# A change to a kernel

A Trainium2 kernel in raw Bass. Each change is traced through the code before it is run; then its result is given, and at the end why.

## The inputs

The reference program's inputs, by name, type and shape:

~~~text
x: float32 [6250, 512]
src: int32 [100000]
dst: int32 [100000]
L0_gnn_eps: float32 []
L0_gnn_W1: float32 [512, 1024]
L0_gnn_b1: float32 [1024]
L0_gnn_g1: float32 [1024]
L0_gnn_be1: float32 [1024]
L0_gnn_W2: float32 [1024, 512]
L0_gnn_b2: float32 [512]
L0_gnn_g2: float32 [512]
L0_gnn_be2: float32 [512]
L1_gnn_W: float32 [512, 512]
L1_gnn_b: float32 [512]
L1_gnn_gamma: float32 [512]
L1_gnn_beta: float32 [512]
~~~

## The kernel

This version passes the check below. Parts that the changes do not touch are left out, as marked.

~~~python
import concourse.bass as bass
from concourse import mybir
from contextlib import ExitStack
F32 = mybir.dt.float32
F32R = mybir.dt.float32r
BF16 = mybir.dt.bfloat16
I16 = mybir.dt.int16
I32 = mybir.dt.int32
ALU = mybir.AluOpType
ACT = mybir.ActivationFunctionType
AX = mybir.AxisListType
BN_EPS = 1e-05
# ... lines 13 to 17 left out
        self.NT = max(k for k in range(1, P + 1) if n % (2 * k) == 0 and (n // (2 * k)) % 2 == 1)
        self.TILES = n // self.NT
        self.PAIRS = self.TILES // 2
        self.W = 2 * self.NT
        self.STEP_TILES = max(k for k in range(1, 6) if self.TILES % k == 0)
        self.CHUNKS = -(-e // P)
        mean = e / self.TILES
        self.WINDOW = -int(-(mean + 3.5 * mean**0.5 + P - 1) // P)
# ... lines 26 to 35 left out
        self.SPLIT = (8, 4)
# ... lines 37 to 52 left out
def sprayed(count):
    most = count // 16 * 16
    return [part for part in ((0, most), (most, count)) if part[0] < part[1]]
# ... lines 56 to 65 left out
class Setup:
    def __init__(self, nc, z, m, sem, at, room):
        self.nc, self.z, self.m = nc, z, m
        T, R = z.TILES, z.ROW_BLOCKS
# ... lines 70 to 94 left out
        self.first = sb("first", [1, T + 2])
# ... lines 96 to 105 left out
        half = P * (R - R // 2)
# ... lines 107 to 136 left out
    def sync(self, sp):
        z, m = self.z, self.m
        R = z.ROW_BLOCKS
# ... lines 140 to 148 left out
        for out, edges, after, landed in ((self.dst_rows, m.dst_d, 0, self.dst_in), (self.src_rows, m.src_d, 0, self.src_in),
                                          (self.next_rows, m.dst_d, 1, self.next_in)):
# ... lines 151 to 173 left out
    def gpsimd(self, pool):
        nc, z, m = self.nc, self.z, self.m
        T, R = z.TILES, z.ROW_BLOCKS
# ... lines 177 to 195 left out
    def tensor(self, pe):
        nc, z, m = self.nc, self.z, self.m
        T, R = z.TILES, z.ROW_BLOCKS
        def turn(out, rows, b):
            at = b * P if b * P < self.HALF else b * P - self.HALF
            return nc.tensor.transpose(out[b * P >= self.HALF][:, at:at + P], rows[:, b, :], m.ident[:])
# ... lines 202 to 227 left out
        for n, (a, b) in enumerate(((0, self.need_cut), (self.need_cut, z.CHUNKS))):
            last = nc.tensor.matmul(m.bank(4 + n)[0:1, 0:b - a], self.weight_column[:], self.at_least[:, a:b],
# ... lines 230 to 234 left out
    def vector(self, dve):
        nc, z, m = self.nc, self.z, self.m
        T, R = z.TILES, z.ROW_BLOCKS
# ... lines 238 to 242 left out
        first, flags = self.first, self.flags
# ... lines 244 to 308 left out
        for S, table in zip(z.SLOTS, m.need):
# ... lines 310 to 317 left out
                nc.vector.tensor_copy(ends[:, 1:, whole:], by_block[:, :, S - 1:S])
        dve.wait_ge(self.eps_landed, 16)
        link(nc.vector.tensor_scalar(m.self_weight[:], self.eps_in[:], 1.0, None, ALU.add))
# ... lines 321 to 327 stand in the diff
    WHOLE_AT = [p for p in range(WINDOW) if p not in SPLIT_AT]
    USES = z.PAIRS * z.ALL_GROUPS
    S = z.SLOTS[layer]
    BLOCKS, PART = z.CHUNKS // S, z.CHUNKS % S
# ... lines 332 to 334 left out
    PER_TILE = WINDOW // 2
# ... lines 336 to 338 left out
    table = m.x_d if layer == 0 else m.x1_d
# ... lines 340 to 342 left out
    PIECES = KM * 2 * z.KD // PIECE
    PIECE_AT = {14 + n * 22 // 15 if layer == 0 else 16 + n: n for n in range(PIECES)}
    assert len(PIECE_AT) == PIECES and max(PIECE_AT) <= 2 * WINDOW
    EARLY = 3 if layer == 0 else 2
    assert EARLY <= SPLIT
    with ExitStack() as ctx:
        sb = lambda name, shape, dt=F32: ctx.enter_context(nc.sbuf_tensor(f"{name}_{layer}", shape, dt))
        sem = PhaseSemaphores(nc, ctx, f"gather{layer}")
# ... lines 351 to 359 left out
        rows_hi, rows_lo = sb("rows_hi", [P, SPLIT, z.D], F32R), sb("rows_lo", [P, SPLIT, z.D], F32R)
# ... lines 361 to 363 left out
        sums = [sb(f"sums{h}", [z.NT, z.D]) for h in range(2)]
# ... lines 365 to 372 left out
        landed = sem("landed")
        part_in = two("part_in")
# ... lines 375 to 383 stand in the diff
        counts_zeroed = sem("counts_zeroed")
# ... lines 385 to 394 stand in the diff
        ended = sem("ended")
        lone_done = sem("lone_done")
# ... lines 397 to 405 left out
        PRODUCT_BANKS = 3 if layer == 0 else 2
        def prod_ps(o):
            return m.bank((4, 5, 7)[o % PRODUCT_BANKS])[:, 0:2 * z.W]
        def tiles(i, h):
            return 2 * i + h
# ... lines 411 to 428 left out
        with nc.Block(name=f"gather{layer}") as block:
            @block.sync
            def _(sp):
# ... lines 432 to 452 left out
                for n in range(2):
                    sp.wait_ge(part_in[n], sp.snap(16 * z.PARTS // 2 * rounds + 16))
                    nc.sync.sem_inc(ended, 1)
                if layer == 0:
                    for q in range(2):
                        load_part(1, q)
                    for n in range(2):
                        sp.wait_ge(part_in[n], sp.snap(16 * z.PARTS // 2 * rounds + 32))
                        nc.sync.sem_inc(ended, 1)
                if layer == 1:
# ... lines 463 to 470 stand in the diff
            @block.gpsimd
            def _(pool):
# ... lines 473 to 476 left out
                def gather(c):
                    nc.gpsimd.indirect_dma_start(
                        slot(c % S), None, table, bass.IndirectOffsetOnAxis(ap=index_of(c), axis=0)
# ... lines 480 to 499 left out
                if layer == 0:
# ... lines 501 to 504 left out
                    nc.gpsimd.sem_inc(waited, 1)
                for c in range(EARLY_SLOTS, S):
                    gather(c)
                rounds = pool.value_load(m.rounds, min_val=1, max_val=z.PAIRS)
                begin = pool.alloc_register(f"pool_begin{layer}")
                pool.reg_mov(begin, 1)
                with pool.Fori(0, rounds) as r:
                    with pool.If_eq(begin, 0):
                        gather_block(r, 0)
                    for b in range(1, BLOCKS + (PART > 0)):
                        gather_block(r, b)
                    pool.reg_mov(begin, 0)
# ... lines 517 to 523 stand in the diff
                before = dve.alloc_register(f"dve_before{layer}")
                dve.reg_mov(before, 0)
                nc.vector.memset(m.bank(1), 0.0).then_inc(agg_zeroed, 1)
                nc.vector.memset(sums[1][:], 0.0).then_inc(own_in[1], OWN_PARTS)
                nc.vector.memset(sums[0][:], 0.0).then_inc(sums_done[0], 1)
                dve.wait_ge(agg_zeroed, 1)
                def low_weight(n, from_, hi, lo):
                    dve.wait_ge(weights_hi, n)
                    nc.vector.tensor_tensor(flat(lo), from_, flat(hi).bitcast(F32), ALU.subtract
                                            ).then_inc(weights_lo, 1)
                def selection(v, h, tile, first):
                    dve.wait_ge(used, tile_done_before(v, h))
                    base = m.tile_bases[:, bass.ds(tile + 1, 1)]
                    nc.vector.tensor_scalar(local[h][:, 0:WINDOW - 1], m.dst_t[:, bass.ds(first, WINDOW - 1)], base, None,
                                            ALU.subtract).then_inc(local_done[h], 1)
# ... lines 539 to 542 left out
                    nc.vector.tensor_tensor(select_r[h][:], m.column_ps[:, None, :].broadcast_to([P, SPLIT, z.NT]),
                                            split_local.broadcast_to([P, SPLIT, z.NT]), ALU.is_equal
                                            ).then_inc(select_done[h], 1)
# ... lines 546 to 548 left out
                    rest = WINDOW - 2 * SPLIT
                    nc.vector.tensor_tensor(select[h][:, SPLIT:, :], m.column_ps[:, None, :].broadcast_to([P, rest, z.NT]),
                                            local[h][:, 2 * SPLIT:, None].broadcast_to([P, rest, z.NT]), ALU.is_equal
                                            ).then_inc(select_done[h], 1)
                def counts(v, h):
                    dve.wait_ge(select_done[h], 2 * v + 2)
                    with nc.allow_low_precision(reason="counts up to WINDOW are exact in bfloat16"):
                        nc.vector.tensor_reduce(edge_count[:, 0, :],
# ... lines 557 to 571 stand in the diff
                        nc.vector.tensor_scalar(lone[h][:], count_ps[0:z.NT, bass.ds(tile, 1)], 0.0, None,
                                                ALU.is_equal).then_inc(lone_done, 1)
                        dve.wait_ge(lone_done, 2 * reads + (2 if h == 0 else 1))
# ... lines 575 to 599 stand in the diff
                if layer == 1:
                    nc.vector.tensor_copy(m.column_ps, m.column[:, 0:z.NT]).then_inc(agg_zeroed, 1)
# ... lines 602 to 604 left out
                if layer == 0:
                    dve.wait_ge(weights_hi, 1)
                    for n in range(W_PARTS):
                        at = slice(n * z.D, (n + 1) * z.D)
                        nc.vector.tensor_tensor(flat(m.w1_lo[:])[:, at], m.weight_in[:, at],
                                                flat(m.w1_hi[:])[:, at].bitcast(F32), ALU.subtract).then_inc(weights_lo, 1)
                else:
# ... lines 612 to 683 stand in the diff
                dve.wait_ge(last_stats, KM)
                nc.vector.bn_aggr(bn_tmp[:, KM - 1, 0:2], stats[:, KM - 1, :])
# ... lines 686 to 694 stand in the diff
                per_pair = pe.value_load(m.per_pair, min_val=0, max_val=z.CHUNKS)
                last_place = pe.value_load(m.last_place, min_val=WINDOW - 2, max_val=WINDOW - 1)
                def agg(h):
                    return m.bank(h)[0:z.NT, :]
# ... lines 699 to 725 stand in the diff
                            place = last_place if p + 1 == WINDOW else p
                            if p > SPLIT_AT[-1] and (n % 2 == 0 or layer == 0):
                                after = p if layer == 0 else p + 1
                                pe.wait_ge(landed, begin + (last_place if after + 1 == WINDOW else after))
                            whole = nc.tensor.matmul(agg(h), select[h][:, WHOLE_AT.index(p), :], of_chunk(pe, first, place),
                                                     start=False, stop=n + 1 == WINDOW, skip_group_check=True)
# ... lines 732 to 742 stand in the diff
                    for k in range(z.KD):
                        for h in range(2):
                            at = (k % (z.KD // 2)) * z.W + h * z.NT
                            last = nc.tensor.transpose(turn_ps[:, k // (z.KD // 2), at:at + z.NT],
# ... lines 747 to 760 stand in the diff
                        else:
                            out, moving = prod_ps(o)[:, 0:z.W], sumsT_hi[:, k, :]
# ... lines 763 to 769 stand in the diff
                        for o in range(z.KD):
                            last = nc.tensor.transpose(m.bank(2 + k)[:, o * P:(o + 1) * P],
                                                       w3_in[:, o * z.D + k * P:o * z.D + (k + 1) * P], m.ident[:])
                    last.then_inc(weight_turned, 1)
                    pe.wait_ge(weights_lo, 1)
                    nc.tensor.matmul(count_ps[0:z.NT, 0:z.TILES], m.zeros[:, 0:z.NT], m.ones[:],
                                     start=True, stop=False, skip_group_check=True).then_inc(counts_zeroed, 1)
                cleared = pe.alloc_register(f"pe_cleared{layer}")
                with pe.Fori(0, z.PAIRS) as i:
                    pe.wait_ge(sums_done[0], i * groups + 1)
                    clear(agg(0)[:, 0:1])
# ... lines 781 to 797 stand in the diff
            @block.scalar
            def _(act):
                if layer == 0:
                    for n in range(2):
                        nc.scalar.sem_inc(m.hidden_stored[n], 16)
# ... lines 803 to 805 left out
                    act.wait_ge(setup.control_ready, 1)
                groups = act.value_load(m.groups, min_val=1, max_val=z.ALL_GROUPS)
# ... lines 808 to 849 stand in the diff
                        act.dma_start(m.weight_in[:, k * z.D:(k + 1) * z.D], m.w2_d[k * P:(k + 1) * P, :]
                                      ).then_inc(weights_in, 16)
# ... lines 852 to 856 left out
                    nc.scalar.activation(flat(m.w3_hi[:]), flat(w3_ps), ACT.Copy).then_inc(weights_hi, 1)
                first0, begin0 = act.alloc_register(f"act_first{layer}"), act.alloc_register(f"act_begin{layer}")
# ... lines 859 to 923 stand in the diff
        dve.wait_ge(act_sem, 1)
        nc.vector.reciprocal(scale[:], tmp[:, :, 2]).then_inc(dve_sem, 1)
# ... lines 926 to 928 left out
        nc.vector.tensor_tensor(bias[:], tmp[:, :, 0], scale[:], ALU.mult).then_inc(dve_sem, 1)
        dve.wait_ge(dve_sem, 4)
        nc.vector.tensor_tensor(bias[:], beta, bias[:], ALU.subtract).then_inc(dve_sem, 1)
    if act is not None:
        act.wait_ge(dve_sem, 1)
        nc.scalar.activation(tmp[:, :, 2], tmp[:, :, 1], ACT.Sqrt, bias=m.bn_eps[:, 0:1]).then_inc(act_sem, 1)
        act.wait_ge(dve_sem, 5)
def hidden_phase(nc, z, m):
    KK = z.KH // 2
    UNITS = 1 + z.PAIRS // 2
    assert z.PAIRS % 4 == 1 and z.KD == 4
    with ExitStack() as ctx:
        sb = lambda name, shape, dt=F32: ctx.enter_context(nc.sbuf_tensor(name, shape, dt))
        sem = PhaseSemaphores(nc, ctx, "hidden")
# ... lines 943 to 946 left out
        scale, bias = sb("scale1", [P, z.KH]), sb("bias1", [P, z.KH])
        loaded = two("loaded")
        rectified = two("rectified")
        hi_done = two("hi_done")
        lo_done = two("lo_done")
        used = sem("used")
        product_done = sem("product_done")
        out_done = sem("out_done")
        product_out = two("product_out")
# ... lines 956 to 963 left out
        with nc.Block(name="hidden") as block:
# ... lines 965 to 982 left out
            def _(act):
# ... lines 984 to 986 left out
                def rectify(u, f):
                    act.wait_ge(loaded[f], 16 * u)
                    for k in range(KK):
                        last = nc.scalar.activation(act_f[f][:, :, k, :], act_f[f][:, :, k, :], ACT.Relu,
                                                    scale=scale[:, f * KK + k:f * KK + k + 1],
                                                    bias=bias[:, f * KK + k:f * KK + k + 1])
                    last.then_inc(rectified[f], 1)
                def high_part(u, f):
                    act.wait_ge(rectified[f], u + 1)
                    if f == 0:
                        act.wait_ge(used, u)
                    else:
                        act.wait_ge(product_done, z.KD * u)
                    nc.scalar.activation(act_hi[f][:], act_f[f][:], ACT.Copy).then_inc(hi_done[f], 1)
                def first(f):
                    for k in range(KK + 1):
                        if k < KK:
                            nc.scalar.activation(m.hidden[:, f * KK + k, :], m.hidden[:, f * KK + k, :], ACT.Relu,
                                                 scale=scale[:, f * KK + k:f * KK + k + 1],
                                                 bias=bias[:, f * KK + k:f * KK + k + 1]
# ... lines 1007 to 1014 left out
                def read_out(u, b, pairs, to):
                    for o in range(z.KD):
                        act.wait_ge(product_done, z.KD * u + o + 1)
                        nc.scalar.activation(m.h2T[:, o, to], out_ps(b, o, pairs), ACT.Identity,
                                             bias=m.b2[:, o:o + 1]).then_inc(out_done, 1)
# ... lines 1020 to 1039 left out
                def low_part(u, f):
                    dve.wait_ge(hi_done[f], u + 1)
                    nc.vector.tensor_tensor(act_lo[f][:], act_f[f][:], act_hi[f][:].bitcast(F32), ALU.subtract
                                            ).then_inc(lo_done[f], 1)
# ... lines 1044 to 1052 left out
                def statistics(u, o):
                    dve.wait_ge(out_done, z.KD * u + o + 1)
                    for a in range(2):
                        pair = 2 * u - 2 + a
                        last = nc.vector.bn_stats(m.stats2[:, o, bass.ds(pair * 6, 6)],
                                                  m.h2T[:, o, bass.ds(pair * z.W, z.W)])
                    return last
# ... lines 1060 to 1111 left out
def rows_phase(nc, z, m, layer):
    featT, tmp = (m.h2T, m.bn_tmp2) if layer == 0 else (m.h3T, m.bn_tmp3)
    gamma, beta = (m.g2, m.be2) if layer == 0 else (m.g3, m.be3)
    table, out_d = (m.x_d, m.x1_d) if layer == 0 else (m.x1_d, m.out_d)
    times = 2.0 if layer == 0 else 1.0
    U = z.STEP_TILES
    STEPS = z.TILES // U
    SW = U * z.NT
    PARTS = 16 * len(sprayed(z.NT))
    BANKS = 8
    RING = 8
    N_ACT = U - 2
    LAST = STEPS - 1
    assert RING <= STEPS and z.D % 2 == 0
    with ExitStack() as ctx:
        sb = lambda name, shape, dt=F32: ctx.enter_context(nc.sbuf_tensor(f"{name}_r{layer}", shape, dt))
        sem = PhaseSemaphores(nc, ctx, f"rows{layer}")
        normed = [sb(f"normed{b}", [P, z.KD, SW]) for b in range(2)]
        AHEAD = len(m.own[layer])
# ... lines 1131 to 1139 left out
        scale, bias = sb("scale", [P, z.KD]), sb("bias", [P, z.KD])
        own_in = [m.own_ahead[layer][i] if i < AHEAD else sem(f"own_in{i}") for i in range(STEPS)]
# ... lines 1142 to 1144 left out
        turned = sem("turned")
# ... lines 1146 to 1152 left out
        stored = [sem(f"stored{i}") for i in range(STEPS)]
# ... lines 1154 to 1170 left out
                def store(i, tiles):
                    for p, q in sprayed(z.NT):
                        sp.dma_start(rows_of(out_d, i)[p:q, tiles, :], rows[i % RING][p:q, tiles, :]
                                     ).then_inc(stored[i], 16)
# ... lines 1175 to 1257 left out
                def turn(k, i, u):
                    return nc.tensor.transpose(m.bank((i * U + u) % BANKS)[0:z.NT, k * P:(k + 1) * P],
                                               normed[i % 2][:, k, :].rearrange("p (n u) -> p u n", u=U)[:, u, :], m.ident[:])
# ... lines 1261 to 1329 left out
def gnn_kernel(nc, x, src, dst, eps, w1, b1, g1, be1, w2, b2, g2, be2, w3, b3, g3, be3, out):
# ... lines 1331 to 1336 left out
    m.x1_d = nc.dram_tensor("x1_d", (z.N, z.D), F32, kind="Internal").ap()
    with ExitStack() as ctx:
# ... lines 1339 to 1341 left out
        m.hidden_stored = [nc.alloc_semaphore(f"hidden_stored{n}") for n in range(2)]
        m.bank = lambda b: psum[:, b, :]
# ... lines 1344 to 1349 left out
        m.first = sb("first", [1, z.TILES + 1], I32)
        control = sb("control", [1, 4], I32)
        m.groups, m.rounds, m.last_place, m.per_pair = (control[:, n:n + 1] for n in range(4))
# ... lines 1353 to 1368 left out
        m.own_ahead = [[nc.alloc_semaphore(f"own_ahead{layer}_{b}") for b in range(n)] for layer, n in enumerate((2, 4))]
# ... lines 1370 to 1373 left out
        features = ExitStack()
# ... lines 1375 to 1423 left out
~~~

## The check

Each version is built for the chip and then run in the instruction-level simulator with its race detector on. The run must end, and the outputs must be finite and agree with the reference within bounds. A version can fail by a data race, a semaphore race, a deadlock, NaN or inf, wrong values, a read of memory that it has not written, or a refusal by the build. The simulator fills memory that was never written with NaN and refuses most reads of bytes that still belong to an earlier tile.

## Change 1, to the kernel above

~~~diff
--- before.py
+++ after.py
@@ -321,7 +321,7 @@
         nc.vector.sem_inc(self.control_ready, 1)
 def gather_phase(nc, z, m, layer):
     KM = z.KH if layer == 0 else z.KD
-    OWN_PARTS = 16 * len(sprayed(z.NT))
+    OWN_PARTS = 16
     SPLIT = z.SPLIT[layer]
     WINDOW = z.WINDOW
     SPLIT_AT, ORDER = z.split_places(layer), z.order(layer)
@@ -375,9 +375,10 @@
         used = sem("used")
         local_done = two("local_done")
         select_done = two("select_done")
-        split_hi = sem("split_hi")
-        split_lo = sem("split_lo")
-        split_used = sem("split_used")
+        each = lambda name, count: [sem(f"{name}{k}") for k in range(count)]
+        split_hi = each("split_hi", SPLIT)
+        split_lo = each("split_lo", SPLIT)
+        split_used = each("split_used", SPLIT)
         own_in = two("own_in")
         sums_done = two("sums_done")
         agg_zeroed = sem("agg_zeroed")
@@ -385,10 +386,10 @@
         turned = sem("turned")
         hi_done = sem("hi_done")
         lo_done = sem("lo_done")
-        product_done = sem("product_done")
-        product_out = sem("product_out")
-        out_done = sem("out_done")
-        rectified = sem("rectified")
+        product_done = each("product_done", KM)
+        product_out = each("product_out", KM)
+        out_done = each("out_done", KM)
+        rectified = each("rectified", KM) if layer == 1 else []
         last_stats = sem("last_stats")
         counted = two("counted")
         waited = sem("waited")
@@ -463,8 +464,9 @@
                     groups = sp.value_load(m.groups, min_val=1, max_val=z.ALL_GROUPS)
                     sp.wait_ge(used, tile_done(groups * z.PAIRS - 1, 1))
                     nc.sync.sem_inc(ended, 1)
-                    sp.wait_ge(split_lo, 2 * SPLIT * z.PAIRS * groups + EARLY)
-                    nc.sync.sem_inc(ended, 1)
+                    for k in range(SPLIT):
+                        sp.wait_ge(split_lo[k], sp.snap(2 * z.PAIRS * groups + (k < EARLY)))
+                        nc.sync.sem_inc(ended, 1)
                     for b in range(len(m.own[1])):
                         for out, from_ in m.loads_ahead(1, b):
                             sp.dma_start(out, from_).then_inc(m.own_ahead[1][b], 16)
@@ -517,7 +519,8 @@
             @block.vector
             def _(dve):
                 nc.vector.sem_inc(lo_done, 1)
-                nc.vector.sem_inc(product_out, PRODUCT_BANKS)
+                for o in range(KM):
+                    nc.vector.sem_inc(product_out[o], 1)
                 if layer == 0:
                     setup.vector(dve)
                 groups = dve.value_load(m.groups, min_val=1, max_val=z.ALL_GROUPS)
@@ -557,15 +560,15 @@
                                                 select_r[h][:].bitcast(F32).rearrange("p k n -> p n k"), AX.X, ALU.add)
                         nc.vector.tensor_reduce(edge_count[:, 1, :], select[h][:].rearrange("p k n -> p n k"),
                                                 AX.X, ALU.add).then_inc(counted[h], 1)
-                def low_rows(v, h, first, a, b):
-                    for k in range(min(a, SPLIT), min(b, SPLIT)):
-                        dve.wait_ge(split_hi, SPLIT * (2 * v + h) + k + 1)
+                def low_rows(use, first, a, b):
+                    for k in range(a, b):
+                        dve.wait_ge(split_hi[k], use)
                         nc.vector.tensor_tensor(rows_lo[:, k, :], of_chunk(dve, first, SPLIT_AT[k]),
-                                                rows_hi[:, k, :].bitcast(F32), ALU.subtract).then_inc(split_lo, 1)
-                def read_sums(reads, tile, h):
+                                                rows_hi[:, k, :].bitcast(F32), ALU.subtract).then_inc(split_lo[k], 1)
+                def read_sums(reads, count, after, tile, h):
                     dve.wait_ge(own_in[h], OWN_PARTS * reads + OWN_PARTS)
                     dve.wait_ge(used, tile_done(reads, 0) if h == 0 else tile_done_before(reads, 1))
-                    dve.wait_ge(turned, reads + (2 if h == 0 else 1))
+                    dve.wait_ge(turned, after if h == 0 else count)
                     if layer == 0:
                         weight = m.self_weight[0:z.NT, :]
                     else:
@@ -575,25 +578,25 @@
                         weight = lone[h][:]
                     nc.vector.scalar_tensor_tensor(sums[h][:], sums[h][:], weight, m.bank(h)[0:z.NT, :], ALU.mult,
                                                    ALU.add).then_inc(sums_done[h], 1)
-                def low_part(job):
-                    dve.wait_ge(product_done, KM * job + 1)
+                def low_part(count, uses):
+                    dve.wait_ge(product_done[KM - 1], count)
                     for b in range(2):
-                        dve.wait_ge(hi_done, 2 * job + b + 1)
+                        dve.wait_ge(hi_done, uses[b])
                         half = slice(b * z.KD // 2, (b + 1) * z.KD // 2)
                         nc.vector.tensor_tensor(
                             sumsT_lo[:, half, :], turn_ps[:, b, 0:z.W * z.KD // 2].rearrange("p (k n) -> p k n", n=z.W),
                             sumsT_hi[:, half, :].bitcast(F32), ALU.subtract).then_inc(lo_done, 1)
-                def add_product(job, pair, o):
-                    dve.wait_ge(out_done, KM * job + o + 1)
+                def add_product(count, pair, o):
+                    dve.wait_ge(out_done[o], count)
                     to = hidden[:, o, :] if layer == 0 else m.h3T[:, o, bass.ds(pair * z.W, z.W)]
-                    nc.vector.tensor_tensor(to, prod_ps(o)[:, 0:z.W], to, ALU.add).then_inc(product_out, 1)
-                def statistics(job, pair, a, b):
+                    nc.vector.tensor_tensor(to, prod_ps(o)[:, 0:z.W], to, ALU.add).then_inc(product_out[o], 1)
+                def statistics(count, after, pair, a, b):
                     for k in range(a, b):
                         if layer == 0:
-                            dve.wait_ge(product_out, KM * job + k + 1 + PRODUCT_BANKS)
+                            dve.wait_ge(product_out[k], after)
                             from_ = hidden[:, k, :]
                         else:
-                            dve.wait_ge(rectified, KM * job + k + 1)
+                            dve.wait_ge(rectified[k], count)
                             from_ = m.h3T[:, k, bass.ds(pair * z.W, z.W)]
                         last = nc.vector.bn_stats(stats[:, k, bass.ds(pair * 6, 6)], from_)
                     return last
@@ -612,72 +615,75 @@
                     dve.wait_ge(counts_zeroed, 1)
                 first0 = dve.alloc_register(f"dve_first{layer}")
                 dve.reg_mov(first0, first_chunk(dve, 0, 0))
-                low_rows(0, 0, dve.snap(first0, min_val=0, max_val=z.CHUNKS - WINDOW + 1), 0, EARLY)
+                low_rows(1, dve.snap(first0, min_val=0, max_val=z.CHUNKS - WINDOW + 1), 0, EARLY)
                 with dve.Fori(0, z.PAIRS) as i:
                     with dve.Fori(0, groups) as g:
                         v = of_use(dve, i, groups, g)
+                        count, after = dve.snap(v + 1), dve.snap(v + 2)
+                        use = [dve.snap(2 * v + n) for n in range(1, 4)]
                         pair = dve.snap(before, min_val=0, max_val=z.PAIRS - 1)
                         first = dve.snap(first0, min_val=0, max_val=z.CHUNKS - WINDOW + 1)
                         next_pair = within(dve, (v + 1) // groups, z.PAIRS, "v counts below pairs times groups")
                         if layer == 1:
-                            low_rows(v, 0, first, EARLY, SPLIT)
-                        read_sums(v, tiles(pair, 1), 1)
+                            low_rows(use[0], first, EARLY, SPLIT)
+                        read_sums(v, count, after, tiles(pair, 1), 1)
                         second = first_chunk(dve, tiles(i, 1), g)
                         if layer == 0:
-                            low_rows(v, 0, first, EARLY, 6)
-                            low_part(v)
-                            low_rows(v, 0, first, 6, SPLIT)
+                            low_rows(use[0], first, EARLY, 6)
+                            low_part(count, use)
+                            low_rows(use[0], first, 6, SPLIT)
                             selection(v, 1, tiles(i, 1), second)
-                            low_rows(v, 1, second, 0, 6)
-                            add_product(v, pair, 0)
-                            read_sums(v, tiles(i, 0), 0)
-                            add_product(v, pair, 1)
-                            statistics(v, pair, 0, 1)
+                            low_rows(use[1], second, 0, 6)
+                            add_product(count, pair, 0)
+                            read_sums(v, count, after, tiles(i, 0), 0)
+                            add_product(count, pair, 1)
+                            statistics(count, after, pair, 0, 1)
                         else:
                             counts(v, 0)
-                            low_part(v)
+                            low_part(count, use)
                             selection(v, 1, tiles(i, 1), second)
-                            low_rows(v, 1, second, 0, SPLIT)
-                            read_sums(v, tiles(i, 0), 0)
-                            add_product(v, pair, 0)
+                            low_rows(use[1], second, 0, SPLIT)
+                            read_sums(v, count, after, tiles(i, 0), 0)
+                            add_product(count, pair, 0)
                             counts(v, 1)
-                            add_product(v, pair, 1)
+                            add_product(count, pair, 1)
                         following = first_chunk(dve, tiles(next_pair, 0), dve.snap((v + 1) % groups))
                         selection(v + 1, 0, tiles(next_pair, 0), following)
                         if layer == 0:
-                            add_product(v, pair, 2)
-                            statistics(v, pair, 1, 2)
-                            low_rows(v, 1, second, 6, 7)
-                            add_product(v, pair, 3)
-                            statistics(v, pair, 2, 3)
-                            low_rows(v, 1, second, 7, SPLIT)
-                            add_product(v, pair, 4)
-                            statistics(v, pair, 3, 4)
-                            low_rows(v + 1, 0, following, 0, 1)
-                            add_product(v, pair, 5)
-                            statistics(v, pair, 4, 5)
-                            low_rows(v + 1, 0, following, 1, 3)
-                            add_product(v, pair, 6)
-                            statistics(v, pair, 5, 6)
-                            add_product(v, pair, 7)
-                            statistics(v, pair, 6, KM)
+                            add_product(count, pair, 2)
+                            statistics(count, after, pair, 1, 2)
+                            low_rows(use[1], second, 6, 7)
+                            add_product(count, pair, 3)
+                            statistics(count, after, pair, 2, 3)
+                            low_rows(use[1], second, 7, SPLIT)
+                            add_product(count, pair, 4)
+                            statistics(count, after, pair, 3, 4)
+                            low_rows(use[2], following, 0, 1)
+                            add_product(count, pair, 5)
+                            statistics(count, after, pair, 4, 5)
+                            low_rows(use[2], following, 1, EARLY)
+                            add_product(count, pair, 6)
+                            statistics(count, after, pair, 5, 6)
+                            add_product(count, pair, 7)
+                            statistics(count, after, pair, 6, KM)
                         else:
-                            add_product(v, pair, 2)
-                            low_rows(v + 1, 0, following, 0, EARLY)
-                            add_product(v, pair, 3)
-                            statistics(v, pair, 0, KM)
+                            add_product(count, pair, 2)
+                            low_rows(use[2], following, 0, EARLY)
+                            add_product(count, pair, 3)
+                            statistics(count, after, pair, 0, KM)
                         dve.reg_mov(first0, following)
                         dve.reg_mov(before, i)
                 uses = dve.snap(groups * z.PAIRS)
-                read_sums(uses, tiles(z.PAIRS - 1, 1), 1)
-                low_part(uses)
+                count, after = dve.snap(uses + 1), dve.snap(uses + 2)
+                read_sums(uses, count, after, tiles(z.PAIRS - 1, 1), 1)
+                low_part(count, [dve.snap(2 * uses + n) for n in (1, 2)])
                 if layer == 0:
                     low_weight(2, m.weight_in[:], m.w2_hi[:], m.w2_lo[:])
-                add_product(uses, z.PAIRS - 1, 0)
+                add_product(count, z.PAIRS - 1, 0)
                 for k in range(KM):
                     if k + 1 < KM:
-                        add_product(uses, z.PAIRS - 1, k + 1)
-                    statistics(uses, z.PAIRS - 1, k, k + 1).then_inc(last_stats, 1)
+                        add_product(count, z.PAIRS - 1, k + 1)
+                    statistics(count, after, z.PAIRS - 1, k, k + 1).then_inc(last_stats, 1)
                     if k:
                         dve.wait_ge(last_stats, k)
                         nc.vector.bn_aggr(bn_tmp[:, k - 1, 0:2], stats[:, k - 1, :])
@@ -686,9 +692,11 @@
             @block.tensor
             def _(pe):
                 nc.tensor.sem_inc(used, USED_START)
-                nc.tensor.sem_inc(split_used, SPLIT)
+                for k in range(SPLIT):
+                    nc.tensor.sem_inc(split_used[k], 1)
                 nc.tensor.sem_inc(turned, 1)
-                nc.tensor.sem_inc(product_done, 1)
+                for o in range(KM):
+                    nc.tensor.sem_inc(product_done[o], 1)
                 if layer == 0:
                     setup.tensor(pe)
                 groups = pe.value_load(m.groups, min_val=1, max_val=z.ALL_GROUPS)
@@ -699,27 +707,26 @@
                 def clear(out):
                     nc.tensor.matmul(out, m.zeros[:, 0:z.NT], m.ones[:, 0:1], start=True, stop=False,
                                      skip_group_check=True)
-                def scatter(i, v, g, tile, h, between):
-                    tile_use = pe.snap(2 * v + h)
+                def scatter(i, v, count, after, use, g, tile, h, between):
                     first = first_chunk(pe, tile, g)
                     begin = pe.snap(i * per_pair + first + 1)
-                    pe.wait_ge(sums_done[h], v + 1)
-                    pe.wait_ge(select_done[h], 2 * v + 2)
+                    pe.wait_ge(sums_done[h], count)
+                    pe.wait_ge(select_done[h], use[1])
                     for n, p in enumerate(ORDER):
                         if n == TURN_AT:
                             between()
                         if p in SPLIT_AT:
                             k = SPLIT_AT.index(p)
-                            pe.wait_ge(split_lo, SPLIT * tile_use + k + 1)
+                            pe.wait_ge(split_lo[k], use[h])
                             high = nc.tensor.matmul(agg(h), select_r[h][:, k, :], rows_hi[:, k, :], start=False,
                                                     stop=False, skip_group_check=True)
                             if n % 2:
                                 high.then_inc(used, 1)
                             nc.tensor.matmul(agg(h), select_r[h][:, k, :], rows_lo[:, k, :], start=False,
-                                             stop=False, skip_group_check=True).then_inc(split_used, 1)
+                                             stop=False, skip_group_check=True).then_inc(split_used[k], 1)
                         else:
                             if n + 1 == WINDOW and layer == 1:
-                                pe.wait_ge(counted[h], v + 1)
+                                pe.wait_ge(counted[h], count)
                                 for c in range(2):
                                     nc.tensor.matmul(count_ps[0:z.NT, bass.ds(tile, 1)], edge_count[:, c, :],
                                                      m.ones[:, 0:1], start=False, stop=c == 1, skip_group_check=True)
@@ -732,11 +739,11 @@
                             if n % 2:
                                 whole.then_inc(used, 1)
                         if h * WINDOW + n + 1 in PIECE_AT:
-                            product(v, PIECE_AT[h * WINDOW + n + 1])
-                def turn(job, bank=None):
-                    pe.wait_ge(lo_done, 2 * job + 1)
+                            product(v, count, after, PIECE_AT[h * WINDOW + n + 1])
+                def turn(job, count, use, bank=None):
+                    pe.wait_ge(lo_done, use[0])
                     for h in range(2):
-                        pe.wait_ge(sums_done[h], job + 1)
+                        pe.wait_ge(sums_done[h], count)
                     if bank is not None:
                         at = within(pe, bank * m.BANK, 2 * m.BANK, "bank 1 or 2")
                         clear(m.psum[0:z.NT, bass.ds(at, 1)])
@@ -747,14 +754,18 @@
                                                        sums[h][:, k * P:(k + 1) * P], m.ident[0:z.NT, 0:z.NT])
                     last.then_inc(turned, 1)
                 parts = [(k, w) for k in range(z.KD) for w in (w_hi, w_lo)]
-                def product(job, piece):
+                def product(job, count, after, piece):
                     if piece == 0:
                         pe.wait_ge(lo_done, 2 * job + 3)
                         pe.wait_ge(weights_lo, W_PARTS)
                     for n in range(piece * PIECE, (piece + 1) * PIECE):
                         o, part = divmod(n, len(parts))
                         if part == 0:
-                            pe.wait_ge(product_out, KM * job + o + 1)
+                            if o < PRODUCT_BANKS:
+                                last_of_bank = max(n for n in range(KM) if n % PRODUCT_BANKS == o)
+                                pe.wait_ge(product_out[last_of_bank], count)
+                            else:
+                                pe.wait_ge(product_out[o - PRODUCT_BANKS], after)
                         k, w = parts[part]
                         if w is w_hi:
                             out, moving = prod_ps(o), sumsT[:, k, :, :].rearrange("p a n -> p (a n)")
@@ -763,7 +774,7 @@
                         last = nc.tensor.matmul(out, w[:, k, o * P:(o + 1) * P], moving, start=part == 0,
                                                 stop=part >= len(parts) - 2, skip_group_check=True)
                         if part == len(parts) - 1:
-                            last.then_inc(product_done, 1)
+                            last.then_inc(product_done[o], 1)
                 if layer == 1:
                     pe.wait_ge(weights_in, 16 * z.KD)
                     for k in range(z.KD):
@@ -781,17 +792,21 @@
                     pe.reg_mov(cleared, 1)
                     with pe.Fori(0, groups) as g:
                         v = of_use(pe, i, groups, g)
-                        scatter(i, v, g, tiles(i, 0), 0, lambda: turn(v, pe.snap(cleared, min_val=1, max_val=2)))
-                        scatter(i, v, g, tiles(i, 1), 1, lambda: None)
+                        count, after = pe.snap(v + 1), pe.snap(v + 2)
+                        use = [pe.snap(2 * v + n) for n in range(1, 3)]
+                        scatter(i, v, count, after, use, g, tiles(i, 0), 0,
+                                lambda: turn(v, count, use, pe.snap(cleared, min_val=1, max_val=2)))
+                        scatter(i, v, count, after, use, g, tiles(i, 1), 1, lambda: None)
                         pe.reg_mov(cleared, 2)
                 uses = pe.snap(groups * z.PAIRS)
-                turn(uses)
-                pe.wait_ge(product_out, KM * uses + 1)
+                count, after = pe.snap(uses + 1), pe.snap(uses + 2)
+                turn(uses, count, [pe.snap(2 * uses + 1)])
+                pe.wait_ge(product_out[max(n for n in range(KM) if n % PRODUCT_BANKS == 0)], count)
                 pe.wait_ge(weights_lo, W_PARTS)
                 for _ in range(14):
                     nc.tensor.matmul(m.bank(4)[:, 0:z.D], w_hi[:, 0, 0:P], w_hi[:, 0, 0:z.D], start=True, stop=True)
                 for piece in range(PIECES):
-                    product(uses, piece)
+                    product(uses, count, after, piece)
                 if layer == 0:
                     for _ in range(14):
                         nc.tensor.matmul(m.bank(2)[:, 0:z.D], w_hi[:, 0, 0:P], w_hi[:, 0, 0:z.D], start=True, stop=True)
@@ -808,42 +823,42 @@
                 per_pair = act.value_load(m.per_pair, min_val=0, max_val=z.CHUNKS)
                 before = act.alloc_register(f"act_before{layer}")
                 act.reg_mov(before, 0)
-                def load_own(v, tile, h):
-                    act.wait_ge(turned, v + 2)
-                    for a, b in sprayed(z.NT):
-                        act.dma_start(sums[h][a:b, :], table[bass.ds(tile * z.NT + a, b - a), :]).then_inc(own_in[h], 16)
-                def high_part(job):
-                    act.wait_ge(turned, job + 2)
-                    act.wait_ge(product_done, KM * job + 1)
+                def load_own(after, tile, h):
+                    act.wait_ge(turned, after)
+                    act.dma_start(sums[h][:], table[bass.ds(tile * z.NT, z.NT), :]).then_inc(own_in[h], 16)
+                def high_part(count, after):
+                    act.wait_ge(turned, after)
+                    act.wait_ge(product_done[KM - 1], count)
                     for b in range(2):
                         nc.scalar.activation(
                             sumsT_hi[:, b * z.KD // 2:(b + 1) * z.KD // 2, :],
                             turn_ps[:, b, 0:z.W * z.KD // 2].rearrange("p (k n) -> p k n", n=z.W),
                             ACT.Copy).then_inc(hi_done, 1)
-                def high_rows(begin, v, h, first, a, b):
-                    for k in range(min(a, SPLIT), min(b, SPLIT)):
-                        act.wait_ge(split_used, SPLIT * (2 * v + h) + k + 1)
+                def high_rows(begin, use, first, a, b):
+                    for k in range(a, b):
+                        act.wait_ge(split_used[k], use)
                         act.wait_ge(landed, begin + (SPLIT_AT[k] + 1))
                         high = nc.scalar.activation(rows_hi[:, k, :], of_chunk(act, first, SPLIT_AT[k]), ACT.Copy)
-                        high.then_inc(split_hi, 1)
-                def store(job, pair, n):
+                        high.then_inc(split_hi[k], 1)
+                def store(after, pair, n):
                     half = slice(n * KM // 2, (n + 1) * KM // 2)
-                    act.wait_ge(product_out, KM * job + (n + 1) * KM // 2 + PRODUCT_BANKS)
+                    for o in range(KM)[half]:
+                        act.wait_ge(product_out[o], after)
                     act.dma_start(m.hidden_d[bass.ds(pair * P, P), n * KM // 2 * z.W:(n + 1) * KM // 2 * z.W],
                                   hidden[:, half, :].rearrange("p k n -> p (k n)")).then_inc(m.hidden_stored[n], 16)
-                def read_product(job, pair, o):
+                def read_product(stored, after, pair, o):
                     if layer == 0 and o % (KM // 2) == 0:
-                        act.wait_ge(m.hidden_stored[o // (KM // 2)], 16 * job + 16)
-                    act.wait_ge(product_done, KM * job + o + 2)
+                        act.wait_ge(m.hidden_stored[o // (KM // 2)], stored)
+                    act.wait_ge(product_done[o], after)
                     to = hidden[:, o, :] if layer == 0 else m.h3T[:, o, bass.ds(pair * z.W, z.W)]
                     bias = m.b1 if layer == 0 else m.b3
-                    nc.scalar.activation(to, prod_ps(o)[:, z.W:], ACT.Identity, bias=bias[:, o:o + 1]).then_inc(out_done, 1)
-                def rectify(job, pair, a, b):
+                    nc.scalar.activation(to, prod_ps(o)[:, z.W:], ACT.Identity, bias=bias[:, o:o + 1]).then_inc(out_done[o], 1)
+                def rectify(after, pair, a, b):
                     for o in range(a, b):
-                        act.wait_ge(product_out, KM * job + o + 1 + PRODUCT_BANKS)
+                        act.wait_ge(product_out[o], after)
                         nc.scalar.sem_inc(waited, 1)
                         features = m.h3T[:, o, bass.ds(pair * z.W, z.W)]
-                        nc.scalar.activation(features, features, ACT.Relu).then_inc(rectified, 1)
+                        nc.scalar.activation(features, features, ACT.Relu).then_inc(rectified[o], 1)
                 if layer == 0:
                     act.wait_ge(weights_lo, W_PARTS)
                     for k in range(z.KH):
@@ -859,65 +874,70 @@
                 act.reg_mov(first0, first_chunk(act, 0, 0))
                 act.reg_mov(begin0, first0)
                 MOST = z.CHUNKS - WINDOW + 1
-                high_rows(act.snap(begin0, min_val=0, max_val=MOST), 0, 0, act.snap(first0, min_val=0, max_val=MOST), 0, EARLY)
+                high_rows(act.snap(begin0, min_val=0, max_val=MOST), 1, act.snap(first0, min_val=0, max_val=MOST), 0, EARLY)
                 with act.Fori(0, z.PAIRS) as i:
                     with act.Fori(0, groups) as g:
                         v = of_use(act, i, groups, g)
+                        count, after = act.snap(v + 1), act.snap(v + 2)
+                        use = [act.snap(2 * v + n) for n in range(1, 4)]
+                        stored = act.snap(16 * v + 16)
                         pair = act.snap(before, min_val=0, max_val=z.PAIRS - 1)
                         first = act.snap(first0, min_val=0, max_val=MOST)
                         begin = act.snap(begin0, min_val=0, max_val=z.PAIRS * z.CHUNKS)
-                        high_rows(begin, v, 0, first, EARLY, 6)
+                        high_rows(begin, use[0], first, EARLY, min(6, SPLIT))
                         second = first_chunk(act, tiles(i, 1), g)
                         begin1 = within(act, i * per_pair + second, z.PAIRS * z.CHUNKS, "chunks landed")
-                        high_part(v)
-                        load_own(v, tiles(i, 0), 0)
+                        high_part(count, after)
+                        load_own(after, tiles(i, 0), 0)
                         if layer == 0:
-                            high_rows(begin, v, 0, first, 6, SPLIT)
-                            high_rows(begin1, v, 1, second, 0, 4)
-                            load_own(v, tiles(i, 1), 1)
-                            high_rows(begin1, v, 1, second, 4, 7)
-                            read_product(v, pair, 0)
-                            high_rows(begin1, v, 1, second, 7, SPLIT)
-                            read_product(v, pair, 1)
+                            high_rows(begin, use[0], first, 6, SPLIT)
+                            high_rows(begin1, use[1], second, 0, 4)
+                            load_own(after, tiles(i, 1), 1)
+                            high_rows(begin1, use[1], second, 4, 7)
+                            read_product(stored, after, pair, 0)
+                            high_rows(begin1, use[1], second, 7, SPLIT)
+                            read_product(stored, after, pair, 1)
                         else:
-                            high_rows(begin1, v, 1, second, 0, SPLIT)
-                            load_own(v, tiles(i, 1), 1)
-                            read_product(v, pair, 0)
-                            read_product(v, pair, 1)
-                            rectify(v, pair, 0, 2)
+                            high_rows(begin1, use[1], second, 0, SPLIT)
+                            load_own(after, tiles(i, 1), 1)
+                            read_product(stored, after, pair, 0)
+                            read_product(stored, after, pair, 1)
+                            rectify(after, pair, 0, 2)
                         next_pair = within(act, (v + 1) // groups, z.PAIRS, "v counts below pairs times groups")
                         following = first_chunk(act, tiles(next_pair, 0), act.snap((v + 1) % groups))
                         round_of = within(act, next_pair % z.PAIRS, z.PAIRS - 1, "a remainder")
                         following_begin = within(act, round_of * per_pair + following, z.PAIRS * z.CHUNKS, "chunks landed")
                         if layer == 0:
-                            high_rows(following_begin, v + 1, 0, following, 0, 1)
-                            read_product(v, pair, 2)
-                            high_rows(following_begin, v + 1, 0, following, 1, 2)
-                            read_product(v, pair, 3)
-                            high_rows(following_begin, v + 1, 0, following, 2, 3)
-                            read_product(v, pair, 4)
-                            store(v, pair, 0)
+                            high_rows(following_begin, use[2], following, 0, 1)
+                            read_product(stored, after, pair, 2)
+                            high_rows(following_begin, use[2], following, 1, 2)
+                            read_product(stored, after, pair, 3)
+                            high_rows(following_begin, use[2], following, 2, EARLY)
+                            read_product(stored, after, pair, 4)
+                            store(after, pair, 0)
                             for o in range(5, KM):
-                                read_product(v, pair, o)
-                            store(v, pair, 1)
+                                read_product(stored, after, pair, o)
+                            store(after, pair, 1)
                         else:
-                            read_product(v, pair, 2)
-                            high_rows(following_begin, v + 1, 0, following, 0, EARLY)
-                            read_product(v, pair, 3)
-                            rectify(v, pair, 2, KM)
+                            read_product(stored, after, pair, 2)
+                            high_rows(following_begin, use[2], following, 0, EARLY)
+                            read_product(stored, after, pair, 3)
+                            rectify(after, pair, 2, KM)
                         act.reg_mov(first0, following)
                         act.reg_mov(begin0, following_begin)
                         act.reg_mov(before, i)
                 uses = act.snap(groups * z.PAIRS)
+                count, after = act.snap(uses + 1), act.snap(uses + 2)
+                stored = act.snap(16 * uses + 16)
                 if layer == 0:
                     act.wait_ge(weights_in, 16 * z.KH)
                     act.wait_ge(used, tile_done(uses - 1, 0))
                     nc.scalar.activation(flat(m.w2_hi[:]), m.weight_in[:], ACT.Copy).then_inc(weights_hi, 1)
-                high_part(uses)
+                high_part(count, after)
                 for o in range(KM):
-                    read_product(uses, z.PAIRS - 1, o)
+                    read_product(stored, after, z.PAIRS - 1, o)
                     if layer == 1:
-                        rectify(uses, z.PAIRS - 1, o, o + 1)
+                        rectify(after, z.PAIRS - 1, o, o + 1)
 def batch_norm_constants(nc, z, m, dve_sem, act_sem, dve, act, gamma, beta, scale, bias, blocks, tmp):
     if dve is not None:
         nc.vector.sem_inc(dve_sem, 1)
~~~

### Trace

1. The hunks, in order.
 - `OWN_PARTS` becomes 16.
 - `split_hi/lo/used` become lists of SPLIT, and `product_done/out`, `out_done`, `rectified` become lists of KM.
 - Sync's layer 1 ending waits on each `split_lo[k]`.
 - Vector gives each `product_out[o]` 1 in place of PRODUCT_BANKS on one semaphore.
 - `low_rows`, `read_sums`, `low_part`, `add_product` and `statistics` take counts already computed; the vector loop and tail follow.
 - Tensor gives 1 to each `split_used[k]` and `product_done[o]`; `scatter`, `turn` and `product` are rewritten.
 - Scalar's `load_own` issues one DMA; `high_rows`, `store`, `read_product`, `rectify`, its loop and tail follow.

2. `own_in`. Does one DMA with 16 match every wait? `memset(sums[1][:], 0.0).then_inc(own_in[1], OWN_PARTS)` gives 16, and `read_sums` waits `OWN_PARTS * reads + OWN_PARTS`.
 - h=1, v=0: 16, met by the memset. v=1: 32, met by the load of trip 0. Tail: 16·uses+16, memset plus `uses` loads.
 - h=0, v=0: 16, met by that trip's load.
 The next load into a buffer waits `turned` ≥ v+2, which follows the turn that read the sums, so two loads of one buffer never fly together. The slice `bass.ds(tile * z.NT, z.NT)` covers exactly `[NT, D]`. The Trainium skill's DMA page says a transfer on k < 16 engines still ends at 16, so the count holds for any NT.

3. The split chain. Layer 0: SPLIT 8, EARLY 3. PE starts each `split_used[k]` at 1. ACT's prologue `high_rows(..., 1, ..., 0, EARLY)` needs 1: met. It raises `split_hi[0..2]` to 1; DVE's `low_rows(1, ...)` raises `split_lo[0..2]` to 1. Trip v=0:
 - ACT uses `use[0]`=1 for k 3..5 and 6..7, then `use[1]`=2 for k 0..7, then `use[2]`=3 for k 0..2.
 - `use[1]`=2 on k=0 needs one lo matmul of tile 0 with k=0, whose `then_inc(split_used[k], 1)` makes 2.
 - PE waits `split_lo[k]` ≥ `use[h]`, 1 for h=0 and 2 for h=1.
 At v=5 the values are 11, 12, 13, equal to 2v+1, 2v+2, 2v+3. Each wait names the preceding use of the same slice, so neither rows_hi nor rows_lo is overwritten before its two matmuls.

4. Did removing `min(a, SPLIT)` leave a bad range? Layer 1 has SPLIT 4, EARLY 2. Its calls are (0,2), (2,4), (0,4), (0,2), with scalar using `min(6, SPLIT)`=4. The ranges with 6 and 7 stand under `layer == 0`, where SPLIT is 8. Vector and scalar cover the same k for each use, so no index leaves the lists.

5. Sync's ending, layer 1: `2 * z.PAIRS * groups + (k < EARLY)`. For k=0: 1 from the prologue, then `use[1]` and `use[2]` per trip, 2·uses+1. For k=3: `use[0]` and `use[1]`, 2·uses. Both totals are reached exactly, so no hang and no early load ahead. `ended` now rises SPLIT times instead of once; no printed line waits on it.

6. `product_done`, starting at 1.
 - `read_product` waits `product_done[o]` ≥ `after` = v+2: 1 plus products of jobs 0..v. At v=0: 2, after product 0 of job 0.
 - `high_part` and `low_part` wait `product_done[KM - 1]` ≥ v+1, all earlier jobs' last product. The Trainium skill says matmuls start and complete in program order, so o=KM-1 covers all reads of sumsT_hi and sumsT_lo by the earlier job.
 The old bound KM·job+1 meant the same.

7. `product_out` and the banks. Layer 0 has KM 8 and banks (4, 5, 7) by o % 3. Can product o overwrite a bank not yet read?
 - o=0: `last_of_bank` = 6, wait v+1: start 1 plus v adds of o=6, so the previous job's last reader of bank 4 has finished. o=1 takes 7; o=2 takes 5.
 - o=3: `product_out[0]` ≥ v+2, this job's add of o=0. o=7 takes `product_out[4]`.
 For v=0, o=0 needs 1: met by the start. ACT's read of that bank precedes the add through `out_done[o]`. Layer 1, 2 banks, KM 4: o=0 and 1 take 2 and 3; o=2 and 3 take 0 and 1. Scalar, vector and tensor thus never share bank 4, 5 or 7 through these accesses.

8. Could the new o=0 wait close a cycle? Product piece 0 already waits `lo_done` ≥ 2v+3, an increment of DVE's `low_part` in trip v, which stands after all eight `add_product` calls of trip v-1. The new condition is already true by then. For o≥3 the needed add depends only on product o-3, ACT's read and DVE's place in the trip, as the old cumulative wait did. No cycle appears.

9. Other counts. `out_done[o]` ≥ v+1 matches one read per job. Layer 0 `statistics` waits `product_out[k]` ≥ v+2, its own job's add. Layer 1 waits `rectified[k]` ≥ v+1, one rectify per job; the empty list in layer 0 is never indexed. `store` waits every o of `range(KM)[half]` ≥ v+2, and `hidden_stored` uses 16v+16, as before. Overwriting hidden next job remains behind `product_done[o]`, behind `lo_done`, behind DVE's last statistics.

10. Turn and tails. `lo_done` ≥ `use[0]` = 2v+1: start 1 plus 2 per job. `select_done` ≥ `use[1]` = 2v+2, and `counted` ≥ v+1, unchanged values. Tail on PE: `turn(uses, count, [2·uses+1])`, then `product_out[6]` (layer 1: 2) ≥ uses+1 before the filler matmuls write bank 4, so its last reader is finished. DVE's tail gives `low_part` 2·uses+1 and 2·uses+2. All match.

11. Resources. Layer 0 goes from 7 single semaphores to 24 plus 24 in lists; layer 1 to 12 plus 16. The printed names stay below the 256 on the core, of which some are reserved, though the whole total cannot be formed. More snapped values live through a trip (six extra on scalar), replacing expressions formerly evaluated at each wait; the register allocator's limits are not printed.

12. Weighing. Every new wait translates to the same or a stricter event, with starts of 1. The riskiest new access is product o=0 writing bank 4 after the previous job's o=6; `pe.wait_ge(product_out[last_of_bank], count)` closes it. What remains is a possible build limit on registers or semaphores that no line shows. The forecast is a pass.

Verdict before the run: it passes the check (chance of passing: 79 in 100).

### Result

The version deadlocked.

~~~text
DeadlockException: Deadlock detected!
simulate(): machine quiescent with 9 timeline(s) still parked — deadlock:
  Core 0: PE waits for DVE, DVE waits for ACT, ACT waits for PE.
  The program has branches, so an instruction said to be still to come may never run.
  Core 0: PE is stuck at I-18423 (Matmult, kernel.py:774): gather1_product_out1 (Sem162) is 2 and must be >= 9. DVE I-17775 (TensorTensor, kernel.py:592) adds 1 on each pass of its loop, and DVE is stuck in that loop at I-21013; 1 more instruction would add to it.
  Core 0: DVE is stuck at I-21013 (FusedRegOps, just before kernel.py:592): gather1_out_done3 (Sem168) is 0 and must be >= 1. ACT I-18959 (Activation, kernel.py:855) would add 1, but comes 1 instruction after I-21094, where ACT is stuck; 1 more instruction would add to it.
  Core 0: ACT is stuck at I-21094 (FusedRegOps, just before kernel.py:855): gather1_product_done3 (Sem160) is 1 and must be >= 2. PE I-18469 (Matmult, kernel.py:774) would add 1, but comes 15 instructions after I-18423, where PE is stuck; 1 more instruction would add to it.
  Core 0: PL is stuck at I-11755 (EventSemaphore, just before kernel.py:480): gather1_used (Sem131) is 24 and must be >= 26. PE I-18086 (Matmult, kernel.py:737) adds 1 on each pass of its loop, and PE is stuck in that loop at I-18423; 17 more instructions would add to it.
  Core 0: SP is stuck at I-10890 (EventSemaphore): gather1_gat
~~~

## Trying a fix

PE is stuck in `product` because `gather1_product_out1` is 2 and must be >= 9. DVE waits for `gather1_out_done3` >= 1, which is `count` at v=0, so the wait before product o=3, `product_out[o - PRODUCT_BANKS]`, should ask for `after` = v+2 = 2, already reached. The 9 comes from `scatter`: the change made `after` its parameter, yet the older line `after = p if layer == 0 else p + 1` rebinds that name to a chunk place; p=8 gives 9. `product(v, count, after, ...)` then receives it. Product 3 never starts, so ACT waits for `gather1_product_done3` and DVE for ACT. The SP line is cut. A repair must keep the parameter intact; renaming the place local to `scatter` does so for both layers. No other printed helper rebinds `count`, `after` or `use`.

~~~diff
--- before.py
+++ after.py
@@ -733,6 +733,6 @@
                             place = last_place if p + 1 == WINDOW else p
                             if p > SPLIT_AT[-1] and (n % 2 == 0 or layer == 0):
-                                after = p if layer == 0 else p + 1
-                                pe.wait_ge(landed, begin + (last_place if after + 1 == WINDOW else after))
+                                reach = p if layer == 0 else p + 1
+                                pe.wait_ge(landed, begin + (last_place if reach + 1 == WINDOW else reach))
                             whole = nc.tensor.matmul(agg(h), select[h][:, WHOLE_AT.index(p), :], of_chunk(pe, first, place),
                                                      start=False, stop=n + 1 == WINDOW, skip_group_check=True)
~~~

With the name `reach`, the wait on `landed` keeps its value and every `product` call in `scatter` receives v+2. Product 3 of job 0 then needs 2 on `product_out[1]`, which the message shows reached. The patch adds no semaphore, register or access. What remains is a second fault later in layer 1, such as its ending, where `ended` rises SPLIT times, or a race the deadlock hid. The printed counts agree, so a pass is likely. Chance of passing: 88 in 100.

The patched version passed the check.

The run confirms that the rebound name was the whole fault that this check could see: layer 1's ending, with `ended` raised once per `split_lo[k]`, ran without a deadlock or race. The patched version was not run on a chip. The patch cures the fault and gives up no overlap and no part of the change. Renaming the parameter `after` of `scatter`, together with its use in the `product` call, would serve equally.

## Why change 1 failed

The deciding rule is Python's local rebinding, and it comes from the code: an assignment in a function body replaces the parameter of the same name for every later use in that call. In the passing kernel `product` took `v` and the piece but no `after`, so the place could use that name without harm.

A chip would park on the same constant; the Trainium skill's page "Debugging Trainium Hangs" lists unsatisfiable semaphore waits as a cause of hangs (not run). Were a trip reached where v+2 exceeds the constant, the wait would instead be too weak (not run).

The trace in hindsight. Step 7 went wrong. It wrote "≥ v+2" for layer 0's o=3, where it holds, and let it stand for layer 1's o=3 too, by taking `after` in `pe.wait_ge(product_out[o - PRODUCT_BANKS], after)` as the value made in PE's loop, without following it through `scatter`. The assignment that replaces it is not a changed line, but it is printed, as is the call to `product` further down the same loop.

Layer 1's product 2 takes the same kind of wait, and PE had passed it on the first trip, so `after` was still v+2 there. Layer 0's waits had been met as well, since the semaphores that the message names are of `gather1`.

Step 8's "No cycle appears" rests on step 7's value. Step 12's claim that every wait translates to "the same or a stricter event" is false: this wait became a constant unrelated to v. Step 1 noted that `scatter` was rewritten, yet no later step looked for assignments in its unchanged lines. The counts in steps 2, 3, 5 and 6 hold on recount.

To carry over. When a change adds a parameter to a function whose old body stays, search the unchanged lines for assignments to that name before each use. Trace a wait's threshold from the call that makes it to the `wait_ge`.
